# Semaphore accounting for the query and attention-output spills from the `qo` buffer to DRAM

A Trainium2 kernel in raw Bass, reviewed for correctness before it was run.

## The reference

~~~python
import numpy as np
import jax
import jax.numpy as jnp
def _softmax(x, axis=-1):
    return jax.nn.softmax(x, axis=axis)
def _gelu(x):
    return jax.nn.gelu(x, approximate=True)
def _silu(x):
    return jax.nn.silu(x)
def _sigmoid(x):
    return jax.nn.sigmoid(x)
def _layernorm(x, axis=-1, eps=1e-05):
    m = jnp.mean(x, axis=axis, keepdims=True)
    v = jnp.var(x, axis=axis, keepdims=True)
    return (x - m) / jnp.sqrt(v + eps)
def _scatter_add(tgt, idx, src, axis=0):
    return tgt.at[idx].add(src)
def _segment_sum(src, seg, n):
    return jax.ops.segment_sum(src, seg, n)
kernel_name = 'mk_flamingo_gated_d1_seqx_r8_93fcab'
def setup_inputs(seed: int=0):
    np.random.seed(seed)
    _w = jnp.asarray
    def _rec_inputs():
        import jax
        import jax.numpy as jnp
        _rk = jax.random.key(seed)
        x = -0.0003929 + 0.9999 * jax.random.normal(jax.random.fold_in(_rk, 1), (8, 56, 512), jnp.float32)
        _lenS = 56 - jax.random.randint(jax.random.fold_in(_rk, 7), (8,), 0, max(1, 56 // 4) + 1, jnp.int32)
        _lenS2 = 1500 - jax.random.randint(jax.random.fold_in(_rk, 8), (8,), 0, max(1, 1500 // 4) + 1, jnp.int32)
        _ctx_4096P = jax.random.normal(jax.random.fold_in(_rk, 11), (8, 16, 512), jnp.float32)
        _ctx_4096c = jax.random.dirichlet(jax.random.fold_in(_rk, 511), 0.3 * jnp.ones((16,), jnp.float32), (8, 1500))
        _ctx_4096t = jnp.einsum('bsk,bkd->bsd', _ctx_4096c, _ctx_4096P)
        _ctx_4096t = _ctx_4096t * jax.lax.rsqrt(jnp.mean(jnp.square(_ctx_4096t)) + 1e-12) * 0.953939
        ctx_4096 = 2.81802e-05 + 1.00001 * (_ctx_4096t + 0.3 * jax.random.normal(jax.random.fold_in(_rk, 611), (8, 1500, 512), jnp.float32))
        _g = jax.random.normal(jax.random.fold_in(_rk, 9001), (2, 1), jnp.float32)
        _g = jnp.sign(_g) * jnp.maximum(jnp.abs(_g), 1.0) + (_g == 0) * 1.0
        g_xattn = _g[0]
        g_ffn = _g[1]
        return (x, ctx_4096, g_xattn, g_ffn)
    x, ctx_4096, g_xattn, g_ffn = _rec_inputs()
    def _L0_xattn_setup():
        import jax, jax.numpy as jnp
        import numpy as np
        B, S, F = (2, 256, 512)
        HQ, HKV, D = (32, 8, 128)
        REP = HQ // HKV
        key = jax.random.key(seed)
        ks = jax.random.split(key, 6)
        scale = 0.02
        return {'query': jax.random.normal(ks[0], (B, S, F), jnp.float32), 'value': jax.random.normal(ks[1], (B, S, F), jnp.float32), 'wq': jax.random.normal(ks[2], (F, HQ * D), jnp.float32) * scale, 'wk': jax.random.normal(ks[3], (F, HKV * D), jnp.float32) * scale, 'wv': jax.random.normal(ks[4], (F, HKV * D), jnp.float32) * scale, 'wo': jax.random.normal(ks[5], (HQ * D, F), jnp.float32) * scale}
    _L0_xattn_all = _L0_xattn_setup()
    _L0_xattn_in = {k: v for k, v in _L0_xattn_all.items() if k in ('wq', 'wk', 'wv', 'wo')}
    del _L0_xattn_all
    def _L0_ffn_setup():
        import jax, jax.numpy as jnp
        import numpy as np
        LORA_SCALING = 1.0 / 2.0
        def _qlora_linear(x, wq, A, B):
            w = jnp.tile(wq, (1, 4))
            base = x @ w.T
            lora = x @ A.T @ B.T
            return base + lora * LORA_SCALING
        key = jax.random.key(seed)
        ks = jax.random.split(key, 10)
        d, h, r = (512, 1376, 2)
        return {'x': jax.random.normal(ks[0], (16, 1, d), dtype=jnp.float32), 'w1q': jax.random.normal(ks[1], (h, d // 4), dtype=jnp.float32) * 0.02, 'a1': jax.random.normal(ks[2], (r, d), dtype=jnp.float32) * 0.02, 'b1': jax.random.normal(ks[3], (h, r), dtype=jnp.float32) * 0.02, 'w3q': jax.random.normal(ks[4], (h, d // 4), dtype=jnp.float32) * 0.02, 'a3': jax.random.normal(ks[5], (r, d), dtype=jnp.float32) * 0.02, 'b3': jax.random.normal(ks[6], (h, r), dtype=jnp.float32) * 0.02, 'w2q': jax.random.normal(ks[7], (d, h // 4), dtype=jnp.float32) * 0.02, 'a2': jax.random.normal(ks[8], (r, h), dtype=jnp.float32) * 0.02, 'b2': jax.random.normal(ks[9], (d, r), dtype=jnp.float32) * 0.02}
    _L0_ffn_all = _L0_ffn_setup()
    _L0_ffn_in = {k: v for k, v in _L0_ffn_all.items() if k in ('w1q', 'a1', 'b1', 'w3q', 'a3', 'b3', 'w2q', 'a2', 'b2')}
    del _L0_ffn_all
    return {'x': x, 'ctx_4096': ctx_4096, 'g_xattn': g_xattn, 'g_ffn': g_ffn, 'L0_xattn_wq': _L0_xattn_in['wq'], 'L0_xattn_wk': _L0_xattn_in['wk'], 'L0_xattn_wv': _L0_xattn_in['wv'], 'L0_xattn_wo': _L0_xattn_in['wo'], 'L0_ffn_w1q': _L0_ffn_in['w1q'], 'L0_ffn_a1': _L0_ffn_in['a1'], 'L0_ffn_b1': _L0_ffn_in['b1'], 'L0_ffn_w3q': _L0_ffn_in['w3q'], 'L0_ffn_a3': _L0_ffn_in['a3'], 'L0_ffn_b3': _L0_ffn_in['b3'], 'L0_ffn_w2q': _L0_ffn_in['w2q'], 'L0_ffn_a2': _L0_ffn_in['a2'], 'L0_ffn_b2': _L0_ffn_in['b2']}
def reference(x, ctx_4096, g_xattn, g_ffn, L0_xattn_wq, L0_xattn_wk, L0_xattn_wv, L0_xattn_wo, L0_ffn_w1q, L0_ffn_a1, L0_ffn_b1, L0_ffn_w3q, L0_ffn_a3, L0_ffn_b3, L0_ffn_w2q, L0_ffn_a2, L0_ffn_b2):
    import jax
    import jax.numpy as jnp
    def _L0_xattn_ref(query, value, wq, wk, wv, wo):
        import jax, jax.numpy as jnp
        import numpy as np
        B, S, F = (2, 256, 512)
        HQ, HKV, D = (32, 8, 128)
        REP = HQ // HKV
        key = value
        b, tq, _ = query.shape
        tk = key.shape[1]
        q = (query @ wq).reshape(b, tq, HQ, D)
        k = (key @ wk).reshape(b, tk, HKV, D)
        v = (value @ wv).reshape(b, tk, HKV, D)
        k = jnp.repeat(k, REP, axis=2)
        v = jnp.repeat(v, REP, axis=2)
        q = q * (1.0 / jnp.sqrt(jnp.asarray(D, q.dtype)))
        scores = jnp.einsum('bqhd,bkhd->bhqk', q, k)
        probs = jax.nn.softmax(scores, axis=-1)
        out = jnp.einsum('bhqk,bkhd->bqhd', probs, v).reshape(b, tq, HQ * D)
        return out @ wo
    def _L0_ffn_ref(x, w1q, a1, b1, w3q, a3, b3, w2q, a2, b2):
        import jax, jax.numpy as jnp
        import numpy as np
        LORA_SCALING = 1.0 / 2.0
        def _qlora_linear(x, wq, A, B):
            w = jnp.tile(wq, (1, 4))
            base = x @ w.T
            lora = x @ A.T @ B.T
            return base + lora * LORA_SCALING
        gate = jax.nn.silu(_qlora_linear(x, w1q, a1, b1))
        up = _qlora_linear(x, w3q, a3, b3)
        return _qlora_linear(gate * up, w2q, a2, b2)
    x = x + jnp.tanh(g_xattn[0]) * _L0_xattn_ref(_layernorm(x, axis=-1), ctx_4096, L0_xattn_wq, L0_xattn_wk, L0_xattn_wv, L0_xattn_wo)
    x = x + jnp.tanh(g_ffn[0]) * _L0_ffn_ref(_layernorm(x, axis=-1), L0_ffn_w1q, L0_ffn_a1, L0_ffn_b1, L0_ffn_w3q, L0_ffn_a3, L0_ffn_b3, L0_ffn_w2q, L0_ffn_a2, L0_ffn_b2)
    return x
_drawn_inputs = setup_inputs
def setup_inputs(seed=0):
    import zlib
    import numpy as np
    out = dict(_drawn_inputs(seed))
    spreads = {}
    factors = {'L0_xattn_wq': 3.655,
     'L0_xattn_wk': 3.659,
     'L0_ffn_a1': 8.0,
     'L0_ffn_b1': 8.0,
     'L0_ffn_a3': 8.0,
     'L0_ffn_b3': 8.0,
     'L0_ffn_a2': 8.0,
     'L0_ffn_b2': 8.0}
    for name, (base, spread) in spreads.items():
        noise = np.random.default_rng([zlib.crc32(name.encode()), seed]).standard_normal(out[name].shape)
        drawn = base * np.exp(spread * noise) if base else spread * noise
        out[name] = jnp.asarray(drawn.astype(out[name].dtype))
    for name, factor in factors.items():
        out[name] = (out[name] * factor).astype(out[name].dtype)
    return out
~~~

## The kernel before

This version passed the check below.

Parts that the change does not touch are left out, as marked.

~~~python
from contextlib import ExitStack
import concourse.bass as bass
from concourse import mybir
F32 = mybir.dt.float32
F32R = mybir.dt.float32r
ALU = mybir.AluOpType
ACT = mybir.ActivationFunctionType
AX = mybir.AxisListType
B, TQ, F = 8, 56, 512
TK = 1500
HQ, HKV, D = 32, 8, 128
REP = HQ // HKV
HID = 1376
EPS = 1e-5
SCALE = 1.0 / float(D) ** 0.5
LORA = 0.5
NF = F // 128
TOK = B * TQ
TT = 112
NT = TOK // TT
G = 2
PAIRS = HKV // G
GH = HQ // G
QUARTERS = 4
CH = 125
NCH = TK // CH
PCH = (2, 4, 2, 4)
PC0 = tuple(sum(PCH[:q]) for q in range(QUARTERS))
PW = tuple(n * CH for n in PCH)
P0 = tuple(n * CH for n in PC0)
THIRDS = 3
T3 = TK // THIRDS
ROWS = 2 * TQ
CPB = 4
NPT = NCH // CPB
VW = 2 * D
HEADS4 = 4
NG4 = HQ // HEADS4
W4 = NF * HEADS4 * D
HQR = HID // 4
HCUT = [(0, 128), (128, 128), (256, HQR - 256)]
HCH = [(q * HQR + o, n, j) for q in range(4) for j, (o, n) in enumerate(HCUT)]
LN_USES = NF
Q_USES = HQ
V_USES = NCH
BODY = 2 * V_USES + PAIRS * (QUARTERS + 1)
GROUP = QUARTERS + B * BODY - QUARTERS
MAIN0 = LN_USES + Q_USES
END = MAIN0 + G * GROUP
U_V01 = 0
U_K = {1: V_USES, 2: V_USES + 5}
U_O = {0: V_USES + 4, 1: V_USES + 9, 2: V_USES + 10 + 16, 3: V_USES + 10 + 17 + 4}
U_KV = V_USES + 10
U_K0 = V_USES + 10 + 17
LOADS_G = 2 + B * QUARTERS
L_MAIN = NG4
L_WO = L_MAIN + G * LOADS_G
L_FFN = L_WO + NG4
def flamingo_kernel(nc, x, ctx, gx, gf, wq, wk, wv, wo, w1, w3, w2, a13, a2, b13, b2, out, q_dram, o_dram):
    es = ExitStack()
    with es:
        def sb(name, shape, dt=F32):
            return es.enter_context(nc.sbuf_tensor(name, shape, dt))
        def sem(name):
            return es.enter_context(nc.semaphore(name))
        stage = sb("stage", [128, 2, W4])
        wk_hi = sb("wk_hi", [128, W4], F32R)
        wk_lo = sb("wk_lo", [128, W4], F32R)
        wv_hi = sb("wv_hi", [128, W4], F32R)
        wv_lo = sb("wv_lo", [128, W4], F32R)
        cx_hi = sb("cx_hi", [128, NF * TK], F32R)
        cx_lo = sb("cx_lo", [128, NF * TK], F32R)
        v_hi = sb("v_hi", [128, NCH * VW], F32R)
        v_lo = sb("v_lo", [128, NCH * VW], F32R)
        k_hi = sb("k_hi", [128, TK], F32R)
        k_lo = sb("k_lo", [128, TK], F32R)
        qo = sb("qo", [128, GH * TOK])
        qs_hi = sb("qs_hi", [128, GH * TQ], F32R)
        qs_lo = sb("qs_lo", [128, GH * TQ], F32R)
        p_sb = sb("p_sb", [128, 2 * TK])
        pt = sb("pt", [128, NPT * CPB * 4 * ROWS], F32R)
        otmp = sb("otmp", [128, 2 * ROWS])
        ident = sb("ident", [128, 128])
        negmax = sb("negmax", [128, 2])
        psum_row = sb("psum_row", [128, 2])
        rinv = sb("rinv", [128, 2])
        stats = sb("stats", [128, NT, 6])
        mv = sb("mv", [128, NT, 2])
        std = sb("std", [128, NT])
        rstd = sb("rstd", [128, NT])
        gates = sb("gates", [128, 2])
        tgate = sb("tgate", [128, 2])
        a13_raw = sb("a13_raw", [128, NF, 4])
        a13_hi = sb("a13_hi", [128, NF, 4], F32R)
        a13_lo = sb("a13_lo", [128, NF, 4], F32R)
        a2_sb = sb("a2_sb", [128, len(HCH), 2])
        banks = es.enter_context(nc.psum_tensor("banks", [128, 8, 512], F32))
        ring = [banks[:, 6, :], banks[:, 7, :]]
        def w4(t):
            return t[:, :].rearrange("p (f n) -> p f n", f=NF)
        wkh, wkl, wvh, wvl = w4(wk_hi), w4(wk_lo), w4(wv_hi), w4(wv_lo)
        def part(t, q):
            return t[:, NF * P0[q]:NF * (P0[q] + PW[q])]
        cxh = [part(cx_hi, q).rearrange("p (f t) -> p f t", f=NF) for q in range(QUARTERS)]
        cxl = [part(cx_lo, q).rearrange("p (f t) -> p f t", f=NF) for q in range(QUARTERS)]
        vh = v_hi[:, :].rearrange("p (c n) -> p c n", c=NCH)
        vl = v_lo[:, :].rearrange("p (c n) -> p c n", c=NCH)
        qo3 = qo[:, :].rearrange("p (h t) -> p h t", h=GH)
        qsh3 = qs_hi[:, :].rearrange("p (h t) -> p h t", h=GH)
        qsl3 = qs_lo[:, :].rearrange("p (h t) -> p h t", h=GH)
        ph = p_sb[:, :].rearrange("p (h t) -> p h t", h=2)
        pt6 = pt[:, :].rearrange("p (g c s h r) -> p g c s h r", g=NPT, c=CPB, s=2, h=2)
        pt3 = pt[:, :].rearrange("p (c n) -> p c n", c=NCH)
        blk_hi = [cx_hi[:, s * W4:(s + 1) * W4].rearrange("p (f n) -> p f n", f=NF) for s in range(2)]
        blk_lo = [cx_lo[:, s * W4:(s + 1) * W4].rearrange("p (f n) -> p f n", f=NF) for s in range(2)]
        x_t = p_sb[0:TT, 0:NT * F].rearrange("p (t n) -> p t n", t=NT)
        XNW = F + 128
        xn_t = qo[0:TT, 0:NT * XNW].rearrange("p (t n) -> p t n", t=NT)
        xT = pt[:, 0:10 * TOK].rearrange("p (s f t) -> p s f t", s=2, f=NF + 1)
        ot_hi = [wk_hi[:, 0:HEADS4 * TOK], wv_hi[:, 0:HEADS4 * TOK]]
        ot_lo = [wk_lo[:, 0:HEADS4 * TOK], wv_lo[:, 0:HEADS4 * TOK]]
        w1h, w1l = cx_hi[:, 2 * W4:2 * W4 + HID], cx_lo[:, 2 * W4:2 * W4 + HID]
        w3h, w3l = v_hi[:, 0:HID], v_lo[:, 0:HID]
        w2h = v_hi[:, HID:HID + 3 * F].rearrange("p (j n) -> p j n", j=3)
        w2l = v_lo[:, HID:HID + 3 * F].rearrange("p (j n) -> p j n", j=3)
        o0 = NT * XNW
        b13_sb = qo[0:4, o0:o0 + 2 * HID].rearrange("p (s n) -> p s n", s=2)
        o0 += 2 * HID
        b2_sb = qo[0:2, o0:o0 + F]
        o0 += F
        t13 = qo[0:4, o0:o0 + TOK]
        o0 += TOK
        t2 = qo[0:2, o0:o0 + TOK]
        flat = stage[:, :, :].rearrange("p s n -> p (s n)")
        act_t = [flat[:, i * TOK:(i + 1) * TOK] for i in range(2)]
        asum = flat[:, 2 * TOK:5 * TOK].rearrange("p (j t) -> p j t", j=3)
        sig_t = [p_sb[:, NT * F + i * TOK:NT * F + (i + 1) * TOK] for i in range(2)]
        ash = k_hi[:, 0:3 * TOK].rearrange("p (j t) -> p j t", j=3)
        asl = k_lo[:, 0:3 * TOK].rearrange("p (j t) -> p j t", j=3)
        x_loaded = sem("x_loaded")
        small_loaded = sem("small_loaded")
        ident_zeroed = sem("ident_zeroed")
        ident_ready = sem("ident_ready")
        staged = [sem("staged0"), sem("staged1")]
        split_hi = sem("split_hi")
        split_done = sem("split_done")
        ln_step = sem("ln_step")
        var_ready = sem("var_ready")
        std_ready = sem("std_ready")
        xn_ready = sem("xn_ready")
        use_full = sem("use_full")
        use_hi = sem("use_hi")
        use_done = sem("use_done")
        q_spilled = [sem(f"q_spilled{j}") for j in range(4)]
        q_loaded = sem("q_loaded")
        qs_hi_ready = sem("qs_hi_ready")
        qs_ready = sem("qs_ready")
        score_full = sem("score_full")
        max_ready = sem("max_ready")
        exp_ready = sem("exp_ready")
        recip_ready = sem("recip_ready")
        prob_ready = sem("prob_ready")
        tr_full = sem("tr_full")
        tr_hi = sem("tr_hi")
        tr_done = sem("tr_done")
        o_spilled = sem("o_spilled")
        o_loaded = [sem(f"o_loaded{j}") for j in range(4)]
        ot_hi_ready = sem("ot_hi_ready")
        ot_ready = sem("ot_ready")
        blk_used = sem("blk_used")
        y_full = sem("y_full")
        gate_ready = sem("gate_ready")
        x1_ready = sem("x1_ready")
        bz_zeroed = sem("bz_zeroed")
        b_loaded = sem("b_loaded")
        a_hi = sem("a_hi")
        a_ready = sem("a_ready")
        t13_full = sem("t13_full")
        t13_ready = sem("t13_ready")
        h_full = sem("h_full")
        h_exp = sem("h_exp")
        ffn_step = sem("ffn_step")
        act_ready = sem("act_ready")
        t2_full = sem("t2_full")
        t2_ready = sem("t2_ready")
        as_hi = sem("as_hi")
        as_ready = sem("as_ready")
        y2_full = sem("y2_full")
        out_ready = sem("out_ready")
        out_stored = sem("out_stored")
        block = es.enter_context(nc.Block())
        def first_use(g, b):
            return MAIN0 + g * GROUP + QUARTERS + b * BODY
        @block.sync
        def _(sp):
            def load(slot, width, src):
                sp.dma_start(stage[:, slot, 0:width], src).then_inc(staged[slot], 16)
            sp.dma_start(x_t, x.rearrange("(t p) n -> p t n", p=TT)).then_inc(x_loaded, 16)
            load(0, W4, wq[0])
            load(1, W4, wq[1])
            sp.dma_start(gates[:, 0:1], gx.partition_broadcast(128)).then_inc(small_loaded, 16)
            sp.dma_start(gates[:, 1:2], gf.partition_broadcast(128)).then_inc(small_loaded, 16)
            sp.dma_start(a13_raw[:, :, :], a13).then_inc(small_loaded, 16)
            sp.dma_start(a2_sb[:, :, :], a2).then_inc(small_loaded, 16)
            def spill_q(k):
                sp.wait_ge(use_done, LN_USES + HEADS4 * (k + 1))
                sp.dma_start(q_dram[k // 4][:, (k % 4) * HEADS4 * TOK:(k % 4 + 1) * HEADS4 * TOK],
                             qo[:, (k % 4) * HEADS4 * TOK:(k % 4 + 1) * HEADS4 * TOK]).then_inc(q_spilled[k % 4], 16)
            for k in range(2, NG4):
                sp.wait_ge(split_done, k - 1)
                load(k % 2, W4, wq[k])
                spill_q(k - 2)
            spill_q(NG4 - 2)
            spill_q(NG4 - 1)
            with sp.Fori(0, G) as g:
                n0 = g * LOADS_G + L_MAIN
                sp.wait_ge(split_done, n0 - 1)
                load(0, W4, wk[g])
                sp.wait_ge(split_done, n0)
                load(1, W4, wv[g])
                for q in range(QUARTERS):
                    sp.wait_ge(split_done, n0 + 1 + q)
                    load(q % 2, NF * PW[q], part(ctx[0], q))
                sp.wait_ge(o_spilled, g * 16)
                for j in range(4):
                    sp.wait_ge(q_spilled[j], 2 * 16)
                sp.dma_start(qo[:, :], q_dram[g]).then_inc(q_loaded, 16)
                with sp.Fori(1, B) as b:
                    for q in range(QUARTERS):
                        sp.wait_ge(split_done, g * LOADS_G + b * QUARTERS + (L_MAIN + 1 + q))
                        load(q % 2, NF * PW[q], part(ctx[b], q))
                sp.wait_ge(use_done, (g + 1) * GROUP + MAIN0)
                sp.dma_start(o_dram[g], qo[:, :]).then_inc(o_spilled, 16)
            for k in range(NG4):
                n = L_WO + k
                sp.wait_ge(split_done, n - 1)
                load(n % 2, W4, wo[(k + 4) % NG4])
                if k == 2:
                    sp.wait_ge(o_spilled, G * 16)
                if 2 <= k < 6:
                    sp.wait_ge(ot_ready, k - 1)
                    c = slice((k - 2) * HEADS4 * TOK, (k - 1) * HEADS4 * TOK)
                    sp.dma_start(qo[:, c], o_dram[0][:, c]).then_inc(o_loaded[k - 2], 16)
            for i, (w, width) in enumerate(((w1, HID), (w3, HID), (w2, 3 * F))):
                sp.wait_ge(split_done, L_FFN + i - 1)
                load((L_FFN + i) % 2, width, w)
            sp.dma_start(x_t, x.rearrange("(t p) n -> p t n", p=TT)).then_inc(x_loaded, 16)
            sp.wait_ge(bz_zeroed, 1)
            sp.dma_start(b13_sb[0:2, 0, :], b13[0]).then_inc(b_loaded, 16)
            sp.dma_start(b13_sb[2:4, 1, :], b13[1]).then_inc(b_loaded, 16)
            sp.dma_start(b2_sb, b2).then_inc(b_loaded, 16)
            for t in range(NT):
                sp.wait_ge(out_ready, t + 1)
                sp.dma_start(out[t * TT:(t + 1) * TT, :], x_t[:, t, :]).then_inc(out_stored, 16)
            sp.wait_ge(out_stored, NT * 16)
            sp.wait_ge(small_loaded, 4 * 16)
        @block.gpsimd
        def _(pool):
            nc.gpsimd.memset(ident[:, :], 0.0).then_inc(ident_zeroed, 1)
            pool.wait_ge(ident_zeroed, 1)
            nc.gpsimd.affine_select(out=ident[:, :], in_=ident[:, :], compare_op=ALU.not_equal, fill=1.0,
                                    base=0, pattern=[[-1, 128]], channel_multiplier=1).then_inc(ident_ready, 1)
            def lo_part(n, slot, width, hi, lo):
                pool.wait_ge(split_hi, n + 1)
                nc.gpsimd.tensor_tensor(lo, stage[:, slot, 0:width], hi.bitcast(F32),
                                        ALU.subtract).then_inc(split_done, 1)
            for k in range(NG4):
                s = k % 2
                lo_part(k, s, W4, cx_hi[:, s * W4:(s + 1) * W4], cx_lo[:, s * W4:(s + 1) * W4])
            with pool.Fori(0, G) as g:
                n0 = g * LOADS_G + L_MAIN
                lo_part(n0, 0, W4, wk_hi[:, :], wk_lo[:, :])
                lo_part(n0 + 1, 1, W4, wv_hi[:, :], wv_lo[:, :])
                with pool.Fori(0, B) as b:
                    for q in range(QUARTERS):
                        lo_part(g * LOADS_G + b * QUARTERS + (L_MAIN + 2 + q), q % 2, NF * PW[q],
                                part(cx_hi, q), part(cx_lo, q))
            for k in range(NG4):
                s = k % 2
                lo_part(L_WO + k, s, W4, cx_hi[:, s * W4:(s + 1) * W4], cx_lo[:, s * W4:(s + 1) * W4])
            lo_part(L_FFN, 0, HID, w1h, w1l)
            lo_part(L_FFN + 1, 1, HID, w3h, w3l)
            lo_part(L_FFN + 2, 0, 3 * F, v_hi[:, HID:HID + 3 * F], v_lo[:, HID:HID + 3 * F])
        @block.scalar
        def _(act):
            copy = ACT.Copy
            def hi_part(n, slot, turn, width, hi):
                act.wait_ge(staged[slot], (turn + 1) * 16)
                nc.scalar.activation(hi, stage[:, slot, 0:width], copy).then_inc(split_hi, 1)
            def take(n, dst, src):
                act.wait_ge(use_full, n + 1)
                nc.scalar.activation(dst, src, copy).then_inc(use_hi, 1)
            def layernorm_std(i):
                act.wait_ge(var_ready, i + 1)
                nc.scalar.activation(std[0:TT, :], std[0:TT, :], ACT.Sqrt).then_inc(std_ready, 1)
            layernorm_std(0)
            hi_part(0, 0, 0, W4, cx_hi[:, 0:W4])
            hi_part(1, 1, 0, W4, cx_hi[:, W4:2 * W4])
            for f in range(NF):
                take(f, xT[:, 0, f, :], ring[f % 2][:, 0:TOK])
            for k in range(NG4):
                for j in range(HEADS4):
                    n = LN_USES + k * HEADS4 + j
                    if k >= 4 and j == 0:
                        act.wait_ge(q_spilled[k % 4], 16)
                    h = (k % 4) * HEADS4 + j
                    act.wait_ge(use_full, n + 1)
                    nc.scalar.activation(qo[:, h * TOK:(h + 1) * TOK], ring[n % 2][:, 0:TOK], copy,
                                         scale=SCALE).then_inc(use_done, 1)
                if k + 2 < NG4:
                    s = k % 2
                    hi_part(k + 2, s, (k + 2) // 2, W4, cx_hi[:, s * W4:(s + 1) * W4])
            def k_use(n, bank, q):
                take(n, k_hi[:, P0[q]:P0[q] + PW[q]], ring[bank][:, 0:PW[q]])
            def v_use(n, bank, c):
                take(n, vh[0:CH, c, :], ring[bank][0:CH, 0:VW])
            def o_use(n, bank):
                take(n, otmp[:, :], ring[bank][:, 2 * ROWS:4 * ROWS])
            def exp_half(step, h):
                act.wait_ge(max_ready, step * 2 + h + 1)
                nc.scalar.activation(ph[0:ROWS, h, :].rearrange("p (t n) -> p t n", t=THIRDS),
                                     banks[0:ROWS, 3 * h:3 * h + 3, 0:T3], ACT.Exp, bias=negmax[0:ROWS, h:h + 1],
                                     accum_out=psum_row[0:ROWS, h:h + 1]).then_inc(exp_ready, 1)
            def transposed(step):
                for j in range(NPT):
                    act.wait_ge(tr_full, step * NPT + j + 1)
                    for h in range(2):
                        ins = nc.scalar.activation(
                            pt6[0:CH, j, :, 0, h, :],
                            banks[0:CH, 3 * h + j, 0:CPB * ROWS].rearrange("p (c r) -> p c r", c=CPB), copy)
                    ins.then_inc(tr_hi, 1)
            def body(g, b, last):
                u = first_use(g, b)
                step = (g * B + b) * PAIRS
                nc.scalar.activation(qsh3, qo3[:, :, bass.ts(b, TQ)], copy).then_inc(qs_hi_ready, 1)
                for c in range(V_USES):
                    v_use(u + c, c % 2, c)
                for p in (0, 1):
                    k0 = U_K[p + 1]
                    exp_half(step + p, 0)
                    k_use(u + k0, k0 % 2, 0)
                    exp_half(step + p, 1)
                    k_use(u + k0 + 1, (k0 + 1) % 2, 1)
                    k_use(u + k0 + 2, k0 % 2, 2)
                    transposed(step + p)
                    k_use(u + k0 + 3, (k0 + 1) % 2, 3)
                    o_use(u + U_O[p], U_O[p] % 2)
                for q in range(QUARTERS):
                    n = U_KV + q + PC0[q]
                    if q == 0:
                        exp_half(step + 2, 0)
                    if q == 3:
                        transposed(step + 2)
                    k_use(u + n, n % 2, q)
                    if q == 0:
                        exp_half(step + 2, 1)
                    for c in range(PCH[q]):
                        v_use(u + n + 1 + c, (n + 1 + c) % 2, PC0[q] + c)
                    if not last:
                        m = (g * LOADS_G + (b + 1) * QUARTERS + (L_MAIN + 2 + q))
                        hi_part(m, q % 2, g * (LOADS_G // 2) + (b + 1) * 2 + (L_MAIN // 2 + 1 + q // 2), NF * PW[q], part(cx_hi, q))
                exp_half(step + 3, 0)
                exp_half(step + 3, 1)
                o_use(u + U_O[2], U_O[2] % 2)
                if not last:
                    for q in range(3):
                        k_use(u + U_K0 + q, (U_K0 + q) % 2, q)
                transposed(step + 3)
                if not last:
                    k_use(u + U_K0 + 3, (U_K0 + 3) % 2, 3)
                    o_use(u + U_O[3], U_O[3] % 2)
                else:
                    o_use(u + U_O[3] - QUARTERS, U_O[3] % 2)
            with act.Fori(0, G) as g:
                t0 = g * (LOADS_G // 2) + L_MAIN // 2
                hi_part(g * LOADS_G + L_MAIN, 0, t0, W4, wk_hi[:, :])
                hi_part(g * LOADS_G + L_MAIN + 1, 1, t0, W4, wv_hi[:, :])
                for q in range(QUARTERS):
                    hi_part(g * LOADS_G + (L_MAIN + 2 + q), q % 2, t0 + 1 + q // 2, NF * PW[q], part(cx_hi, q))
                for q in range(QUARTERS):
                    k_use(first_use(g, 0) - QUARTERS + q, q % 2, q)
                act.wait_ge(q_loaded, (g + 1) * 16)
                with act.Fori(0, B - 1) as b:
                    body(g, b, False)
                body(g, B - 1, True)
            act.wait_ge(small_loaded, 4 * 16)
            nc.scalar.activation(tgate[:, :], gates[:, :], ACT.Tanh).then_inc(gate_ready, 1)
            nc.scalar.activation(a13_hi[:, :, :], a13_raw[:, :, :], copy).then_inc(a_hi, 1)
            for k in range(NG4):
                n, s = L_WO + k, k % 2
                if k >= 2:
                    act.wait_ge(blk_used, k - 1)
                hi_part(n, s, n // 2, W4, cx_hi[:, s * W4:(s + 1) * W4])
                if k >= 4:
                    act.wait_ge(o_loaded[k - 4], 16)
                nc.scalar.activation(ot_hi[s], qo[:, (k % 4) * HEADS4 * TOK:(k % 4 + 1) * HEADS4 * TOK],
                                     copy).then_inc(ot_hi_ready, 1)
            hi_part(L_FFN, 0, L_FFN // 2, HID, w1h)
            hi_part(L_FFN + 1, 1, L_FFN // 2, HID, w3h)
            hi_part(L_FFN + 2, 0, L_FFN // 2 + 1, 3 * F, v_hi[:, HID:HID + 3 * F])
            layernorm_std(1)
            for f in range(NF + 1):
                take(END + f, xT[:, 0, f, :], ring[f % 2][:, 0:TOK])
            act.wait_ge(t13_full, 1)
            nc.scalar.activation(t13, ring[1][0:4, 0:TOK], copy, scale=LORA).then_inc(t13_ready, 1)
            for c, (_, n, _) in enumerate(HCH):
                act.wait_ge(h_full, c + 1)
                if c >= 2:
                    act.wait_ge(act_ready, c - 1)
                nc.scalar.activation(sig_t[c % 2][0:n, :], banks[0:n, c % 2, 0:TOK], ACT.Exp,
                                     scale=-1.0).then_inc(h_exp, 1)
            act.wait_ge(t2_full, 1)
            nc.scalar.activation(t2, ring[0][0:2, 0:TOK], copy, scale=LORA).then_inc(t2_ready, 1)
            act.wait_ge(act_ready, len(HCH))
            for j, (_, n) in enumerate(HCUT):
                nc.scalar.activation(ash[0:n, j, :], asum[0:n, j, :], copy).then_inc(as_hi, 1)
        @block.vector
        def _(dve):
            def rest(n, dst, src, hi, skipped=Q_USES):
                dve.wait_ge(use_hi, n + 1 - skipped)
                nc.vector.tensor_tensor(dst, src, hi.bitcast(F32), ALU.subtract).then_inc(use_done, 1)
            def layernorm(i, xs):
                for t in range(NT):
                    nc.vector.bn_stats(stats[0:TT, t, :], x_t[:, t, :]).then_inc(ln_step, 1)
                for t in range(NT):
                    dve.wait_ge(ln_step, step_of[0] + t + 1)
                    nc.vector.bn_aggr(mv[0:TT, t, :], stats[0:TT, t, :]).then_inc(ln_step, 1)
                dve.wait_ge(ln_step, step_of[0] + 2 * NT)
                nc.vector.tensor_scalar(std[0:TT, :], mv[0:TT, :, 1], EPS, None, ALU.add).then_inc(var_ready, 1)
                dve.wait_ge(std_ready, i + 1)
                nc.vector.reciprocal(rstd[0:TT, :], std[0:TT, :]).then_inc(ln_step, 1)
                dve.wait_ge(ln_step, step_of[0] + 2 * NT + 1)
                for t in range(NT):
                    ins = nc.vector.tensor_scalar(xn_t[:, t, 0:F], x_t[:, t, :], mv[0:TT, t, 0:1], rstd[0:TT, t:t + 1],
                                                  ALU.subtract, ALU.mult)
                    if not xs:
                        ins.then_inc(xn_ready, 1)
                        continue
                    ins.then_inc(ln_step, 1)
                step_of[0] += 2 * NT + 1
            step_of = [0]
            dve.wait_ge(x_loaded, 16)
            layernorm(0, False)
            for f in range(NF):
                rest(f, xT[:, 1, f, :], ring[f % 2][:, 0:TOK], xT[:, 0, f, :], skipped=0)
            def k_use(n, bank, q):
                c = slice(P0[q], P0[q] + PW[q])
                rest(n, k_lo[:, c], ring[bank][:, 0:PW[q]], k_hi[:, c])
            def v_use(n, bank, c):
                rest(n, vl[0:CH, c, :], ring[bank][0:CH, 0:VW], vh[0:CH, c, :])
            def o_use(n, bank, b, p, skipped=Q_USES):
                dve.wait_ge(use_hi, n + 1 - skipped)
                nc.vector.tensor_tensor(qo3[:, p * REP:(p + 1) * REP, bass.ts(b, TQ)],
                                        ring[bank][:, 0:2 * ROWS].rearrange("p (h t) -> p h t", h=REP),
                                        otmp[:, :].rearrange("p (h t) -> p h t", h=REP),
                                        ALU.add).then_inc(use_done, 1)
            def max_half(step, h):
                dve.wait_ge(score_full, step * 2 + h + 1)
                nc.vector.tensor_reduce(negmax[0:ROWS, h:h + 1], banks[0:ROWS, 3 * h:3 * h + 3, 0:T3], AX.XY,
                                        ALU.max, negate=True).then_inc(max_ready, 1)
            def normalise(step, h):
                n = step * 2 + h + 1
                dve.wait_ge(exp_ready, n)
                nc.vector.reciprocal(rinv[0:ROWS, h:h + 1], psum_row[0:ROWS, h:h + 1]).then_inc(recip_ready, 1)
                dve.wait_ge(recip_ready, n)
                nc.vector.tensor_scalar(ph[0:ROWS, h, :], ph[0:ROWS, h, :], rinv[0:ROWS, h:h + 1], None,
                                        ALU.mult).then_inc(prob_ready, 1)
            def transposed(step):
                for j in range(NPT):
                    dve.wait_ge(tr_hi, step * NPT + j + 1)
                    for h in range(2):
                        ins = nc.vector.tensor_tensor(
                            pt6[0:CH, j, :, 1, h, :],
                            banks[0:CH, 3 * h + j, 0:CPB * ROWS].rearrange("p (c r) -> p c r", c=CPB),
                            pt6[0:CH, j, :, 0, h, :].bitcast(F32), ALU.subtract)
                    ins.then_inc(tr_done, 1)
            def body(g, b, last):
                u = first_use(g, b)
                step = (g * B + b) * PAIRS
                dve.wait_ge(qs_hi_ready, g * B + b + 1)
                nc.vector.tensor_tensor(qsl3, qo3[:, :, bass.ts(b, TQ)], qsh3.bitcast(F32),
                                        ALU.subtract).then_inc(qs_ready, 1)
                for c in range(V_USES):
                    v_use(u + c, c % 2, c)
                for p in (0, 1):
                    k0 = U_K[p + 1]
                    max_half(step + p, 0)
                    max_half(step + p, 1)
                    normalise(step + p, 0)
                    k_use(u + k0, k0 % 2, 0)
                    normalise(step + p, 1)
                    k_use(u + k0 + 1, (k0 + 1) % 2, 1)
                    k_use(u + k0 + 2, k0 % 2, 2)
                    transposed(step + p)
                    k_use(u + k0 + 3, (k0 + 1) % 2, 3)
                    o_use(u + U_O[p], U_O[p] % 2, b, p)
                max_half(step + 2, 0)
                max_half(step + 2, 1)
                for q in range(QUARTERS):
                    n = U_KV + q + PC0[q]
                    if q == 0:
                        normalise(step + 2, 0)
                    if q == 3:
                        transposed(step + 2)
                    k_use(u + n, n % 2, q)
# ... lines 506 to 518 left out
                if not last:
                    k_use(u + U_K0 + 3, (U_K0 + 3) % 2, 3)
                    o_use(u + U_O[3], U_O[3] % 2, b, 3)
                else:
                    o_use(u + U_O[3] - QUARTERS, U_O[3] % 2, b, 3)
            with dve.Fori(0, G) as g:
# ... lines 525 to 530 left out
            nc.vector.tensor_tensor(a13_lo[:, :, :], a13_raw[:, :, :], a13_hi[:, :, :].bitcast(F32),
                                    ALU.subtract).then_inc(a_ready, 1)
            for k in range(NG4):
                dve.wait_ge(ot_hi_ready, k + 1)
                nc.vector.tensor_tensor(ot_lo[k % 2], qo[:, (k % 4) * HEADS4 * TOK:(k % 4 + 1) * HEADS4 * TOK],
                                        ot_hi[k % 2].bitcast(F32), ALU.subtract).then_inc(ot_ready, 1)
            dve.wait_ge(ot_ready, NG4)
            nc.vector.memset(b13_sb, 0.0).then_inc(bz_zeroed, 1)
            dve.wait_ge(gate_ready, 1)
# ... lines 540 to 554 left out
            for c, (_, n, j) in enumerate(HCH):
# ... lines 556 to 567 left out
                if c < 3:
                    nc.vector.tensor_copy(asum[0:n, j, :], ac).then_inc(act_ready, 1)
                else:
                    nc.vector.tensor_tensor(asum[0:n, j, :], asum[0:n, j, :], ac, ALU.add).then_inc(act_ready, 1)
            for j, (_, n) in enumerate(HCUT):
# ... lines 573 to 580 left out
        def _(pe):
# ... lines 582 to 598 left out
            pe.wait_ge(use_done, LN_USES)
            for k in range(NG4):
                pe.wait_ge(split_done, k + 1)
                wh, wl = blk_hi[k % 2], blk_lo[k % 2]
                for j in range(HEADS4):
                    n = LN_USES + k * HEADS4 + j
                    bank_free(n)
                    for f in range(NF):
# ... lines 607 to 658 left out
            def body(g, b, last):
# ... lines 660 to 690 left out
                if not last:
                    pe.wait_ge(split_done, n1 + 4)
                    k_use(u + U_K0 + 3, (U_K0 + 3) % 2, 0, 3)
                    weigh(u + U_O[3], U_O[3] % 2, step + 3, 3)
                else:
                    weigh(u + U_O[3] - QUARTERS, U_O[3] % 2, step + 3, 3)
            with pe.Fori(0, G) as g:
# ... lines 698 to 703 left out
            pe.wait_ge(tr_done, G * B * PAIRS * NPT)
            for k in range(NG4):
                pe.wait_ge(split_done, L_WO + k + 1)
                pe.wait_ge(ot_ready, k + 1)
                wh, wl = blk_hi[k % 2], blk_lo[k % 2]
                for j in range(HEADS4):
                    for t in range(NT):
                        c = slice(j * TOK + t * TT, j * TOK + (t + 1) * TT)
                        first, last = k == 0 and j == 0, k == NG4 - 1 and j == HEADS4 - 1
                        ins = three(banks[0:TT, t, :], ot_hi[k % 2][:, c], ot_lo[k % 2][:, c], wh[:, j, :], wl[:, j, :],
                                    first, last)
                        if last:
                            ins.then_inc(y_full, 1)
                if k < NG4 - 1:
                    ins.then_inc(blk_used, 1)
            pe.wait_ge(xn_ready, 2 * NT)
# ... lines 720 to 754 left out
def kernel(x, ctx_4096, g_xattn, g_ffn, L0_xattn_wq, L0_xattn_wk, L0_xattn_wv, L0_xattn_wo, L0_ffn_w1q,
# ... lines 756 to 771 left out
    arrays = {
# ... lines 773 to 775 left out
        "gf": c(np.asarray(g_ffn)[:1]),
        "wq": blocks(L0_xattn_wq, NG4),
        "wk": blocks(L0_xattn_wk, G),
        "wv": blocks(L0_xattn_wv, G),
        "wo": c(np.asarray(L0_xattn_wo).reshape(NG4, HEADS4, D, F).transpose(0, 2, 1, 3).reshape(NG4, 128, -1)),
        "w1": c(np.asarray(L0_ffn_w1q).T),
        "w3": c(np.asarray(L0_ffn_w3q).T),
# ... lines 783 to 789 left out
    args = [nc.dram_tensor(n, a.shape, mybir.dt.from_np(a.dtype), kind="ExternalInput").ap() for n, a in arrays.items()]
    out = nc.dram_tensor("out", (TOK, F), F32, kind="ExternalOutput").ap()
    q_dram = nc.dram_tensor("q_dram", (G, 128, GH * TOK), F32).ap()
    o_dram = nc.dram_tensor("o_dram", (G, 128, GH * TOK), F32).ap()
    flamingo_kernel(nc, *args, out, q_dram, o_dram)
    r = run(nc, [arrays], core_ids=[0])
    return r.results[0]["out"].reshape(B, TQ, F)
~~~

## The change

The `qo` buffer is written to DRAM in eight query chunks before the main loop, then once per group with attention outputs. The change puts the last query chunk's spill on the same semaphore as the per-group output spills, renamed `qo_spilled`, so that one counter follows the buffer from the end of the query phase onward. Waits on that counter move up by one step of 16, and `q_spilled[3]` is expected to reach only 16. The wait in the query phase picks its semaphore by the same condition on `k` as the spill does.

~~~diff
--- before.py
+++ after.py
@@ -162,9 +162,9 @@
         prob_ready = sem("prob_ready")
         tr_full = sem("tr_full")
         tr_hi = sem("tr_hi")
         tr_done = sem("tr_done")
-        o_spilled = sem("o_spilled")
+        qo_spilled = sem("qo_spilled")
         o_loaded = [sem(f"o_loaded{j}") for j in range(4)]
         ot_hi_ready = sem("ot_hi_ready")
         ot_ready = sem("ot_ready")
         blk_used = sem("blk_used")
@@ -204,9 +204,9 @@
             sp.dma_start(a2_sb[:, :, :], a2).then_inc(small_loaded, 16)
             def spill_q(k):
                 sp.wait_ge(use_done, LN_USES + HEADS4 * (k + 1))
                 sp.dma_start(q_dram[k // 4][:, (k % 4) * HEADS4 * TOK:(k % 4 + 1) * HEADS4 * TOK],
-                             qo[:, (k % 4) * HEADS4 * TOK:(k % 4 + 1) * HEADS4 * TOK]).then_inc(q_spilled[k % 4], 16)
+                             qo[:, (k % 4) * HEADS4 * TOK:(k % 4 + 1) * HEADS4 * TOK]).then_inc(qo_spilled if k == NG4 - 1 else q_spilled[k % 4], 16)
             for k in range(2, NG4):
                 sp.wait_ge(split_done, k - 1)
                 load(k % 2, W4, wq[k])
                 spill_q(k - 2)
@@ -220,24 +220,24 @@
                 load(1, W4, wv[g])
                 for q in range(QUARTERS):
                     sp.wait_ge(split_done, n0 + 1 + q)
                     load(q % 2, NF * PW[q], part(ctx[0], q))
-                sp.wait_ge(o_spilled, g * 16)
+                sp.wait_ge(qo_spilled, (g + 1) * 16)
                 for j in range(4):
-                    sp.wait_ge(q_spilled[j], 2 * 16)
+                    sp.wait_ge(q_spilled[j], (2 if j < 3 else 1) * 16)
                 sp.dma_start(qo[:, :], q_dram[g]).then_inc(q_loaded, 16)
                 with sp.Fori(1, B) as b:
                     for q in range(QUARTERS):
                         sp.wait_ge(split_done, g * LOADS_G + b * QUARTERS + (L_MAIN + 1 + q))
                         load(q % 2, NF * PW[q], part(ctx[b], q))
                 sp.wait_ge(use_done, (g + 1) * GROUP + MAIN0)
-                sp.dma_start(o_dram[g], qo[:, :]).then_inc(o_spilled, 16)
+                sp.dma_start(o_dram[g], qo[:, :]).then_inc(qo_spilled, 16)
             for k in range(NG4):
                 n = L_WO + k
                 sp.wait_ge(split_done, n - 1)
                 load(n % 2, W4, wo[(k + 4) % NG4])
                 if k == 2:
-                    sp.wait_ge(o_spilled, G * 16)
+                    sp.wait_ge(qo_spilled, (G + 1) * 16)
                 if 2 <= k < 6:
                     sp.wait_ge(ot_ready, k - 1)
                     c = slice((k - 2) * HEADS4 * TOK, (k - 1) * HEADS4 * TOK)
                     sp.dma_start(qo[:, c], o_dram[0][:, c]).then_inc(o_loaded[k - 2], 16)
@@ -301,9 +301,9 @@
             for k in range(NG4):
                 for j in range(HEADS4):
                     n = LN_USES + k * HEADS4 + j
                     if k >= 4 and j == 0:
-                        act.wait_ge(q_spilled[k % 4], 16)
+                        act.wait_ge(qo_spilled if k == NG4 - 1 else q_spilled[k % 4], 16)
                     h = (k % 4) * HEADS4 + j
                     act.wait_ge(use_full, n + 1)
                     nc.scalar.activation(qo[:, h * TOK:(h + 1) * TOK], ring[n % 2][:, 0:TOK], copy,
                                          scale=SCALE).then_inc(use_done, 1)
~~~

## The check

The check is the build for the chip, then a run in the instruction-level simulator with its race detector on. The run must end, and the outputs must be finite and agree with the reference within bounds. The ways it can end:

A. it passes
B. a data race: two accesses to the same memory (SBUF, PSUM or DRAM) that nothing orders, a PSUM bank conflict among them
C. a semaphore race: a wait that different increments can meet, or an increment or clear that is not ordered with a wait and can change what the wait sees
D. deadlock or hang: instructions wait on each other for ever, whether the build finds the cycle, the simulator stops, or the run times out
E. NaN or inf turns up in an output or on the way
F. wrong values: finite, but they differ from the reference by more than the check allows
G. a read of memory that was never written or still holds another tile's data, or an access out of bounds
H. the build refuses the kernel: no space, an operand or instruction that the hardware rules do not allow, or a check of the builder such as low-precision accumulation
I. the chip stops the program with an error

## The review, before the run

The change touches only semaphores. Shapes, dtypes, PSUM banks and arithmetic are the same as in the version that passed, so the work is to recount increments against waits. The constants are `NG4 = 8`, `HEADS4 = 4`, `LN_USES = 4`, `G = 2`.

**Increments after the change.**
- `q_spilled[0..2]` each get two spills (k and k+4), so they end at 32.
- `q_spilled[3]` gets only spill 3, so it ends at 16.
- `qo_spilled` gets spill 7 (16), then `o_dram[0]` (32), then `o_dram[1]` (48). All three are issued by SP.

**SP's main-loop waits.** `sp.wait_ge(qo_spilled, (g + 1) * 16)` needs 16 at g=0, which is spill 7, and 32 at g=1, which adds `o_dram[0]`. `(2 if j < 3 else 1) * 16` matches the new totals. Together they cover all eight spills before `q_dram[g]` is read and before `qo` is overwritten. Safe in count.

**SP's output phase.** `sp.wait_ge(qo_spilled, (G + 1) * 16)` is 48, which means both output spills have landed before `o_dram[0]` is reloaded. Safe in count.

**Shared semaphore.** Each later increment of `qo_spilled` is issued only after SP has waited for the earlier total. No two DMAs on it are in flight together, so partial counts cannot mix.

**ACT's query phase, k = 4, 5, 6.** The wait is still `q_spilled[k % 4] >= 16`, met by spills 0, 1 and 2. The second increment of each comes only after ACT has passed that wait, because the spill needs the `use_done` counts of the new chunk. Unchanged and safe.

**ACT's query phase, k = 7.** This is the place that deserves the least trust. The line is now `act.wait_ge(qo_spilled if k == NG4 - 1 else q_spilled[k % 4], 16)`. ACT is about to overwrite heads 12 to 15 of `qo`, which hold chunk 3. The hazard is a write over data that spill 3 may still be reading, so the needed event is spill 3, and that still increments `q_spilled[3]`. The new wait names the semaphore of spill 7 instead, which is the spill of the data ACT has yet to write.

Tracing it with numbers:
- ACT finishes k=0..6, which brings `use_done` to 4 + 28 = 32.
- At k=7, j=0, ACT blocks on `qo_spilled >= 16`, with `qo_spilled` at 0.
- SP finishes its load loop through `spill_q(5)`, which needs 28. It then passes `spill_q(6)`, which needs `LN_USES + 4 * 7 = 32`.
- `spill_q(7)` runs `sp.wait_ge(use_done, LN_USES + HEADS4 * (k + 1))`, which needs 36.
- The four missing increments come from ACT's activations for heads 28 to 31, which sit behind its blocked wait.

No other increment can release ACT. The two `o_dram` spills are later in SP's program and behind the same wait. In this phase DVE adds to `use_done` only for the four layernorm uses, already counted. PE can fill at most the two ring banks and then needs ACT to free one. GpSimd waits on `split_hi`, which ACT also drives. ACT waits for SP and SP waits for ACT, on every run and whatever the timing.

**Could something else be reported first?** Up to that point the instructions and orderings equal the earlier version's. Chunk 7 is never written, so no race on heads 12 to 15 arises. Nothing non-finite or unwritten is read before the stall. The build gets no new operand or allocation, and the number of semaphores is unchanged.

The wait at k=7 should have stayed on `q_spilled[3]` at 16.

Chances: A 2%, B 1%, C 2%, D 93%, E 0%, F 1%, G 0%, H 1%, I 0%.

Forecast: D

## The result

The version deadlocked.

~~~text
DeadlockException: Deadlock detected!
simulate(): machine quiescent with 42 timeline(s) still parked — deadlock:
  core 0 I-1230: parked on SemWait { wait: SyncWait { sync_type: semaphore, id: 113, ant_name: Some("use_hi"), wait_mode: sem_ge_reg, wait_value: None, wait_reg: Some("DVE_tmp_1227") }, receive_overhead_ns: 7 }
  core 0 I-1232: parked on DeviceAcquire { device: Engine { engine: DVE, component: WAIT_STAGE }, role: OTHER, parts: DeviceParts { mask: 65535, mode: 0 } }
  core 0 I-2552: parked on DeviceAcquire { device: Engine { engine: PE, component: WAIT_STAGE }, role: OTHER, parts: DeviceParts { mask: 65535, mode: 0 } }
  core 0 I-2552: parked on SemWait { wait: SyncWait { sync_type: semaphore, id: 114, ant_name: Some("use_done"), wait_mode: sem_ge_imm, wait_value: Some(33), wait_reg: None }, receive_overhead_ns: 29 }
  core 0 I-2553: parked on DeviceAcquire { device: Engine { engine: PE, component: WAIT_STAGE }, role: OTHER, parts: DeviceParts { mask: 65535, mode: 0 } }
  core 0 I-2554: parked on DeviceAcquire { device: Engine { engine: PE, component: WAIT_STAGE }, role: OTHER, parts: DeviceParts { mask: 65535, mode: 0 } }
  core 0 I-2555: parked on DeviceAcquire { device: Engine { engine: PE, component: WAIT_STAGE }, role: OTHER, parts: DeviceParts { mask: 65535, mode: 0 } }
  core 0 I-2556: parked on DeviceAcquire { device: Engine { engine: PE, component: WAIT_STAGE }, role: OTHER, parts: DeviceParts { mask: 65535, mode: 0 } }
  core 0 I-2557: parked on DeviceAcquire { device: Engine { engine: PE, component: WAIT_STAGE }, role: OTHER, parts: DeviceParts { mask: 65535, mode: 0 } }
  core 0 I-2558: parked on DeviceAcquire { device: Engine { engine: PE, component: WAIT_STAGE }, role: OTHER, parts: DeviceParts { mask: 65535, mode: 0 } }
  core 0 I-2559: parked on DeviceAcquire { device: Engine { engine: PE, component: WAIT_STAGE }, role: OTHER, parts: DeviceParts { mask: 65535, mode: 0 } }
  core 0 I-2567: parked on DeviceAcquire { device: Engine { engine: PE, component: WAIT_STAGE }, role: OTHER, parts: DeviceParts { ma
~~~

## The repair

A later version passed the same check. Against the failing version:

~~~diff
--- before.py
+++ after.py
@@ -296,19 +296,19 @@
             layernorm_std(0)
             hi_part(0, 0, 0, W4, cx_hi[:, 0:W4])
             hi_part(1, 1, 0, W4, cx_hi[:, W4:2 * W4])
             for f in range(NF):
                 take(f, xT[:, 0, f, :], ring[f % 2][:, 0:TOK])
             for k in range(NG4):
                 for j in range(HEADS4):
                     n = LN_USES + k * HEADS4 + j
                     if k >= 4 and j == 0:
-                        act.wait_ge(qo_spilled if k == NG4 - 1 else q_spilled[k % 4], 16)
+                        act.wait_ge(q_spilled[k % 4], 16)
                     h = (k % 4) * HEADS4 + j
                     act.wait_ge(use_full, n + 1)
                     nc.scalar.activation(qo[:, h * TOK:(h + 1) * TOK], ring[n % 2][:, 0:TOK], copy,
                                          scale=SCALE).then_inc(use_done, 1)
                 if k + 2 < NG4:
                     s = k % 2
                     hi_part(k + 2, s, (k + 2) // 2, W4, cx_hi[:, s * W4:(s + 1) * W4])
             def k_use(n, bank, q):
                 take(n, k_hi[:, P0[q]:P0[q] + PW[q]], ring[bank][:, 0:PW[q]])
~~~

## Why

The fault is one line in ACT's query phase: `act.wait_ge(qo_spilled if k == NG4 - 1 else q_spilled[k % 4], 16)`. At k = 7, before its first head, ACT waits for the first 16 of `qo_spilled`. That increment comes from the spill of chunk 7, whose data ACT itself has yet to write.

**Code order on ACT, the waiter.** In the trip k = 7, j = 0, the wait stands before the `nc.scalar.activation(qo[:, h * TOK:(h + 1) * TOK], ...)` that carries `.then_inc(use_done, 1)`. The activations of heads 28 to 31 all follow it.

**Code order on SP, the holder.** `spill_q(NG4 - 1)` is SP's last call before its main loop. In it, `sp.wait_ge(use_done, LN_USES + HEADS4 * (k + 1))` comes before the DMA. For k = 7 the value is 4 + 4 * 8 = 36. Only after that wait is the DMA issued that increments `qo_spilled`.

**Arithmetic.** The layernorm phase gives `use_done` = 4. ACT's trips k = 0 to 6 add 28, which makes 32. `spill_q(6)` needs 32 and passes. `spill_q(7)` needs 36, and the missing four are ACT's activations behind the blocked wait. The other increments of `qo_spilled` are the `o_dram[g]` spills, later in SP's program. Nothing breaks the cycle, and no choice of timing avoids it.

**The tool's message.** A parked PE instruction waits for `use_done` at `wait_value: Some(33)`, which fits a counter standing at 32. The ring has two banks. If `bank_free(n)` waits for the use two places back, 33 is the wait of the third head of chunk 7, with uses 32 and 33 already filling both banks. The body of `bank_free` is left out above, so that reading is an inference.

The DVE entry waits on `use_hi` with a register value. `use_hi` comes only from ACT's `take`, and ACT does none in the query phase, so DVE is stuck behind ACT. PE and DVE are victims, not links of the cycle. The printed message breaks off before any ACT or SP entry, so the two ends of the cycle are read from the code rather than from the tool.

**The repair.** The one changed line becomes `act.wait_ge(q_spilled[k % 4], 16)`. At k = 7 this is `q_spilled[3]`, which spill 3 raises to 16 once `use_done` reaches 4 + 16 = 20, a count that ACT's trips up to k = 3 supply, so it does not depend on anything behind the wait at k = 7. ACT then writes heads 12 to 15, `use_done` reaches 36, and spill 7 goes out.

It is a cure and not a way round the check. Spill 3 is the DMA that reads the part of `qo` that chunk 7 overwrites, so the wait is once more on the event that makes the overwrite safe.

The rest of the change stays in the version that passed: the rename, spill 7 on `qo_spilled`, `(g + 1) * 16`, `(2 if j < 3 else 1) * 16` and `(G + 1) * 16`. Spill 7 on `qo_spilled` is a link of the cycle only because ACT waited on it too early; none of those lines had to be changed.

## On a chip

A chip would hang too, because the cycle lies in the program order of ACT and SP and in semaphore counts, not in a rule of the simulator. The Trainium skill's "Debugging Trainium Hangs" lists an unsatisfiable set of semaphore waits among the causes of kernel hangs, and such a run would end in an execute timeout. This version was not run on a chip.

## The review in hindsight

The review named the line, the letter and the numbers before the run. The deciding step was to ask which event ACT's wait has to stand for: "the needed event is spill 3, and that still increments `q_spilled[3]`." From there it put both programs in order and found `use_done` at 32 against the 36 that `spill_q(7)` needs.

It also closed the other ways out, by listing who else could raise `use_done` or `qo_spilled` in that phase. Its remark that PE can fill two ring banks and then stops agrees with the parked wait at 33. Its last line, that the wait should have stayed on `q_spilled[3]` at 16, is the repair that passed. The evidence shows no real flaw in it.

## What to carry to other kernels

When an increment moves to another semaphore, go through every wait on the old one and ask which trip's increment it stands for. A wait that guards the reuse of a buffer part stands for the earlier trip's transfer out of that part, so it has to prove that transfer complete, as a wait on the semaphore which that transfer increments does, and not wait for the current trip's transfer. Then put the waiter and the issuer of the increment in code order, and check that the increment does not itself depend on work placed after the wait. A parked wait in a deadlock report can belong to a victim; here its value, 33, agreed with the count of 32 worked out from the code, but the cycle itself had to be read from the programs of ACT and SP.
